# A change to a kernel

A Trainium2 kernel in raw Bass for eight cores. Each change is traced through the code before it is run; then its result is given, and at the end why.

## The inputs

From the reference program:

~~~python
kernel_name = 'mk_recurrent_d1_jaxref_1024_cfa0e4'
def setup_inputs(seed: int = 0):
    np.random.seed(seed)
    _w = jnp.asarray
    def _L0_attn_setup():
        import jax, jax.numpy as jnp
        import numpy as np
        N_HEADS = 16
        WINDOW = 128
        EPS = 1e-06
        NEG_INF = -1e+30
        def _l2norm(t):
            n = jnp.sqrt(jnp.sum(t * t, axis=-1, keepdims=True))
            return t / jnp.maximum(n, EPS)
        key = jax.random.key(seed)
        ks = jax.random.split(key, 5)
        B, T, D = (2, 2048, 1024)
        scale = 1.0 / np.sqrt(D)
        return {'x': jax.random.normal(ks[0], (B, T, D), dtype=jnp.float32), 'Wq': jax.random.normal(ks[1], (D, D), dtype=jnp.float32) * scale, 'Wk': jax.random.normal(ks[2], (D, D), dtype=jnp.float32) * scale, 'Wv': jax.random.normal(ks[3], (D, D), dtype=jnp.float32) * scale, 'Wo': jax.random.normal(ks[4], (D, D), dtype=jnp.float32) * scale}
    _L0_attn_in = _L0_attn_setup()
    def _L0_ffn_setup():
        import jax, jax.numpy as jnp
        import numpy as np
        DIM = 1024
        HIDDEN = 3072
        SCALE = 1.0 / 127.0
        def _dequant(w_int, dtype):
            return w_int.astype(dtype) * jnp.asarray(SCALE, dtype)
        key = jax.random.key(seed)
        k_x, k_g, k_u, k_d = jax.random.split(key, 4)
        x = jax.random.normal(k_x, (4, 2048, DIM), dtype=jnp.float32)
        w_gate = jax.random.randint(k_g, (HIDDEN, DIM), -127, 128, dtype=jnp.int32)
        w_up = jax.random.randint(k_u, (HIDDEN, DIM), -127, 128, dtype=jnp.int32)
        w_down = jax.random.randint(k_d, (DIM, HIDDEN), -127, 128, dtype=jnp.int32)
        return {'x': x, 'w_gate': w_gate, 'w_up': w_up, 'w_down': w_down}
    _L0_ffn_in = _L0_ffn_setup()
    _d = {
        "L0_attn_x": _L0_attn_in["x"],
        "L0_attn_Wq": _L0_attn_in["Wq"],
        "L0_attn_Wk": _L0_attn_in["Wk"],
        "L0_attn_Wv": _L0_attn_in["Wv"],
        "L0_attn_Wo": _L0_attn_in["Wo"],
        "L0_ffn_w_gate": _L0_ffn_in["w_gate"],
        "L0_ffn_w_up": _L0_ffn_in["w_up"],
        "L0_ffn_w_down": _L0_ffn_in["w_down"],
    }
    _x0 = _d["L0_attn_x"]
    _d["L0_attn_x"] = jax.random.normal(jax.random.fold_in(jax.random.key(seed), 1), (32, 2048, 1024), dtype=_x0.dtype)
    del _x0
    return _d
~~~

## The kernel

This version passes the check below. Parts that the changes do not touch are left out, as marked.

~~~python
import numpy as np
import ml_dtypes
import contextlib
import concourse.bass as bass
import concourse.mybir as mybir
from concourse.bass_utils import run_bass_kernel_spmd
F32 = mybir.dt.float32
BF16 = mybir.dt.bfloat16
I32 = mybir.dt.int32
AF = mybir.ActivationFunctionType
ALU = mybir.AluOpType
AX = mybir.AxisListType
B, T, D, H, HD, WIN, FF = 32, 2048, 1024, 16, 64, 128, 3072
NCORES = 8
SEQ_PER_CORE = B // NCORES
NT = 512
TILES_PER_SEQ = T // NT
NTILES = SEQ_PER_CORE * TILES_PER_SEQ
LAST = NTILES - 1
TCN = NT // 128
DCN = D // 128
HCN = FF // 128
EPS_LN = 1e-5
EPS_L2 = 1e-6
C127 = float(np.float32(1.0 / 127.0))
C127SQ = float(np.float32(1.0 / 16129.0))
ATTN_W = ("wq", "wk", "wv", "wo")
def _make_consts():
# ... lines 29 to 39 left out
    return eb.astype(ml_dtypes.bfloat16), np.eye(128, dtype=ml_dtypes.bfloat16)
def pj_n(kind, g, eh, tc):
    at = 4 * eh + tc
    if kind == "q":
        return 16 + 24 * g + at
    at += 8 * (kind == "v")
    return at if g == 0 else 16 + 24 * (g - 1) + 8 + at
def nu_n(kind, g, eh, tc):
    at = 4 * eh + tc
    if kind == "q":
        return 8 + 16 * g + at
    return at if g == 0 else 16 * g + at
def vu_n(g, eh, tc):
    return 8 * g + 4 * eh + tc
def kt_n(kind, g, tc):
    if kind == "q":
        return 4 + 8 * g + tc
    return tc if g == 0 else 8 * g + tc
def two_keys(g, qb):
    return qb < 3 or (g % TILES_PER_SEQ < 3 and g < LAST)
QK_N = {}
for _g in range(NTILES):
    for _qb in range(TCN):
        for _ci in range(2 if two_keys(_g, _qb) else 1):
            QK_N[_g, _qb, _ci] = len(QK_N)
QK_END = [QK_N[g, 3, 1 if two_keys(g, 3) else 0] + 1 for g in range(NTILES)]
def fill_counts(g):
    proj = [1, 2, 1, 1, 2, 1, 1, 1] if g < LAST else [1, 2, 1, 6]
    attn = [3 if two_keys(g, qb) else 2 for qb in range(TCN)]
    return proj, attn
def build_nc():
    nc = bass.Bass("TRN2", target_bir_lowering=False)
    x_in = nc.dram_tensor("x", [SEQ_PER_CORE, T, D], F32, kind="ExternalInput").ap()
    w_in = {}
    for nm, shp, dt in [("wq", [D, D], F32), ("wk", [D, D], F32),
# ... lines 75 to 77 left out
        w_in[nm] = nc.dram_tensor(nm, shp, dt, kind="ExternalInput").ap()
    eb_in = nc.dram_tensor("eb", [2, 128, H * 128], BF16, kind="ExternalInput").ap()
    id_in = nc.dram_tensor("ident", [128, 128], BF16, kind="ExternalInput").ap()
    out = nc.dram_tensor("out", [SEQ_PER_CORE, T, D], F32, kind="ExternalOutput").ap()
    wT = {nm: nc.dram_tensor(nm + "T_s", [2, 128, 4096], BF16, kind="Internal").ap()
          for nm in ATTN_W}
    for nm in ("wg", "wu", "wd"):
        wT[nm] = nc.dram_tensor(nm + "T_s", [24, 128, 1024], BF16, kind="Internal").ap()
    def x_rows(g):
        s1, j1 = divmod(g, TILES_PER_SEQ)
        return x_in[s1, NT * j1:NT * (j1 + 1), :].rearrange("(tc tp) d -> tp tc d", tp=128)
    def out_rows(g, tc):
        s1, j1 = divmod(g, TILES_PER_SEQ)
        r0 = NT * j1 + 128 * tc
        return out[s1, r0:r0 + 128, :]
    with contextlib.ExitStack() as stack:
        def sb(name, shape, dt):
            return stack.enter_context(nc.sbuf_tensor(name, shape, dt))
        def ps(name, shape, dt):
            return stack.enter_context(nc.psum_tensor(name, shape, dt))
        def mk(name):
            return stack.enter_context(nc.semaphore(name))
        XL = sb("XL", [128, 4096], F32)
        XE = sb("XE", [128, 4096], F32)
        XN = [sb(f"XN{i}", [128, 4096], BF16) for i in range(2)]
        TM = sb("TM", [128, 4096], BF16)
        QF = sb("QF", [128, 4096], BF16)
        KF = [sb(f"KF{i}", [128, 4096], BF16) for i in range(2)]
        VP = [sb(f"VP{i}", [128, 4160], BF16) for i in range(2)]
        PT = sb("PT", [128, 4096], BF16)
        SBS = sb("SBS", [128, 4096], BF16)
        HID = sb("HID", [128, 12288], BF16)
        GBUF = sb("GBUF", [128, 1024], F32)
        AOF = sb("AOF", [128, 1024], BF16)
        SQ = sb("SQ", [128, 1024], F32)
        TSC = sb("TSC", [128, 1024], BF16)
        EB = sb("EB", [128, 4096], BF16)
        IDT = sb("IDT", [128, 128], BF16)
        CST = sb("CST", [128, 4], F32)
        STAT = sb("STAT", [128, 256], F32)
        WA = [sb(f"WA{i}", [128, 4096], BF16) for i in range(3)]
        WGU = [sb(f"WGU{i}", [128, 3072], BF16) for i in range(3)]
        WD = [sb(f"WD{i}", [128, 2048], BF16) for i in range(2)]
        psA = ps("psA", [128, 2048], F32)
        psB = ps("psB", [128, 2048], F32)
        def st(c, w=1):
            return STAT[:, c:c + w]
        def bank(b):
            return (psA if b < 4 else psB)[:, 512 * (b % 4):512 * (b % 4) + 512]
        LNS4, LNSS4, LNM4, LNMSQ4, LNV4, LNR4, LNMR4 = (4 * i for i in range(7))
        RZ0 = 160
        def gu_slot(i):
            return WGU[(i % 9) // 3][:, 1024 * (i % 3):1024 * (i % 3) + 1024]
        def wd_slot(hc2):
            return (WD[0][:, :], WD[1][:, :], WA[2][:, 0:2048], WA[2][:, 2048:4096])[hc2 % 4]
        def pin_attn(i):
            return (WD[0][:, 0:1024], WD[1][:, 0:1024], QF[:, 0:1024], QF[:, 1024:2048],
                    QF[:, 2048:3072], QF[:, 3072:4096])[i % 6]
        def pin_wd(i):
            return (WGU[0][:, 0:1536], WGU[1][:, 0:1536], WGU[2][:, 0:1536],
                    PT[:, 0:1536], PT[:, 2048:3584])[i % 5]
        def pin_gu(i):
            i %= 8
            return (WD[i][:, 0:1024] if i < 2 else
                    HID[:, 1024 * (i - 2):1024 * (i - 1)])
        eb_ld, id_ld, x_ld, xe_ld = mk("eb_ld"), mk("id_ld"), mk("x_ld"), mk("xe_ld")
        pina_ld = [mk(f"pina_ld{i}") for i in range(6)]
        pinw_ld = [mk(f"pinw_ld{i}") for i in range(5)]
        ping_ld = [mk(f"ping_ld{i}") for i in range(8)]
        wa_ld = [mk(f"wa_ld{i}") for i in range(3)]
        gu_ld = [mk(f"gu_ld{i}") for i in range(9)]
        wd_ld = [mk(f"wd_ld{i}") for i in range(4)]
        wT_st = {(nm, eh): mk(f"{nm}{eh}T_st") for nm in ATTN_W for eh in range(2)}
        wd_st = mk("wd_st")
        gu_st = [mk(f"gu_st{i}") for i in range(3)]
        out_st = mk("out_st")
        pa_done, pw_done, pg_done = mk("pa_done"), mk("pw_done"), mk("pg_done")
        xt_done, pj_done, kt_done = mk("xt_done"), mk("pj_done"), mk("kt_done")
        qk_even = mk("qk_even")
        qk_done, av_done, at_done = mk("qk_done"), mk("av_done"), mk("at_done")
        wo_done, ga_done, up_done, dn_done = mk("wo_done"), mk("ga_done"), mk("up_done"), mk("dn_done")
        pa_ev, pw_ev, pg_ev = mk("pa_ev"), mk("pw_ev"), mk("pg_ev")
        lnst, lnsq, lnap = mk("lnst"), mk("lnsq"), mk("lnap")
        xn_ev, sq_done, rt_done, kt_ev, v_ev = (mk("xn_ev"), mk("sq_done"), mk("rt_done"),
                                               mk("kt_ev"), mk("v_ev"))
        ex_done, ao_ev, s_ev, sil_done, gs_done = (mk("ex_done"), mk("ao_ev"), mk("s_ev"),
                                                  mk("sil_done"), mk("gs_done"))
        cst_done, ones_done = mk("cst_done"), mk("ones_done")
        lnrc, lnad, red_done, nrm_step, nrm_done = (mk("lnrc"), mk("lnad"), mk("red_done"),
                                                   mk("nrm_step"), mk("nrm_done"))
        em_done, rz_done, an_done, hid_done = (mk("em_done"), mk("rz_done"), mk("an_done"),
                                              mk("hid_done"))
        sg_done, ax_done = mk("sg_done"), mk("ax_done")
        ln_step = mk("ln_step")
        def pe_program(t):
            holder = {}
            def take(b):
                if b in holder:
                    t.wait_ge(*holder.pop(b))
            def xn_transpose(g):
                for tc in range(TCN):
                    t.wait_ge(lnad, 4 * g + tc + 1)
                    take(tc)
                    bc = bank(tc).bitcast(BF16)
                    for dc in range(DCN):
                        i = t.transpose(bc[:, 128 * dc:128 * dc + 128],
                                        TM[:, 1024 * tc + 128 * dc:1024 * tc + 128 * dc + 128],
                                        IDT[:, :])
                    i.then_inc(xt_done, 1)
                    holder[tc] = (xn_ev, 4 * g + tc + 1)
            def project(kind, g, eh, slot, load_n):
                t.wait_ge(wa_ld[slot], 16 * load_n)
                for tc in range(TCN):
                    t.wait_ge(xn_ev, 4 * g + tc + 1)
                    take(tc)
                    for dc in range(DCN):
# ... lines 194 to 197 left out
                    i.then_inc(pj_done, 1)
                    holder[tc] = ((v_ev, vu_n(g, eh, tc) + 1) if kind == "v" else
                                  (nrm_done, nu_n(kind, g, eh, tc) + 1))
            def qk_transpose(kind, g):
                for tc in range(TCN):
                    t.wait_ge(nrm_done, nu_n(kind, g, 1, tc) + 1)
                    take(tc)
                    bc = bank(tc).bitcast(BF16)
                    for ec in range(DCN):
                        i = t.transpose(bc[:, 128 * ec:128 * ec + 128],
                                        TM[:, 1024 * tc + 128 * ec:1024 * tc + 128 * ec + 128],
                                        IDT[:, :])
                    i.then_inc(kt_done, 1)
                    holder[tc] = (kt_ev, kt_n(kind, g, tc) + 1)
            def ffn_unit(g, hc):
                f = HCN * g + hc
# ... lines 214 to 232 left out
            def prep_gu(n):
                for j in range(3):
                    i = 3 * n + j
                    t.wait_ge(ping_ld[i % 8], 16 * (i // 8 + 1))
                    take(4 + j)
                    bc = bank(4 + j).bitcast(BF16)
                    src = pin_gu(i)
                    for c in range(8):
                        m = t.transpose(bc[:, 128 * c:128 * c + 128],
                                        src[:, 128 * c:128 * c + 128], IDT[:, :])
                    m.then_inc(pg_done, 1)
                    holder[4 + j] = (pg_ev, i + 1)
            def attend(g, qb, fill):
                n_ci = 2 if two_keys(g, qb) else 1
                for ci in range(n_ci):
                    kc = qb + ci
                    kf, kcc = (KF[g % 2], kc) if kc < TCN else (KF[(g + 1) % 2], 0)
                    if ci == 0 and qb == 0:
                        t.wait_ge(kt_ev, kt_n("q", g, 3) + 1)
                    if kc == TCN:
                        t.wait_ge(kt_ev, kt_n("k", g + 1, 3) + 1)
                    for b in range(4):
                        take(b)
# ... lines 256 to 269 left out
                    fill(1)
                t.wait_ge(v_ev, vu_n(g, 1, 3) + 1)
                if qb + n_ci > TCN:
                    t.wait_ge(v_ev, vu_n(g + 1, 1, 3) + 1)
                for b in range(4):
                    t.wait_ge(em_done, 4 * QK_N[g, qb, n_ci - 1] + b + 1)
                    take(b)
                    for h in range(4 * b, 4 * b + 4):
                        for ci in range(n_ci):
                            kc = qb + ci
                            vp, vcc = (VP[g % 2], kc) if kc < TCN else (VP[(g + 1) % 2], 0)
                            i = t.matmul(psA[:, 128 * h:128 * h + 65],
                                         PT[:, 2048 * ci + 128 * h:2048 * ci + 128 * h + 128],
# ... lines 283 to 297 left out
                for half in range(2):
                    n = 8 * g + 2 * qb + half
                    if qb == 0:
                        t.wait_ge(wa_ld[1 + half], 16 * ((4 + half if g < LAST else 3) + 3 * g))
                    take(2 + half)
                    for ec in range(DCN):
# ... lines 304 to 308 left out
            def down(g):
                for b in range(8):
                    take(b)
                for hc2 in range(12):
# ... lines 313 to 316 left out
                    for j in range(2):
                        hc = 2 * hc2 + j
                        for tc in range(TCN):
                            for dh in range(2):
                                i = t.matmul(bank(2 * tc + dh),
# ... lines 322 to 346 left out
            for i in range(16):
# ... lines 348 to 358 left out
                holder[b0 + 1] = (pw_ev, i + 1)
            for g in range(NTILES):
                at = [0]
                def fill(n):
                    for _ in range(n):
                        if g == 0 and at[0] < 16:
                            prep_gu(at[0])
                        elif g > 0 and at[0] < HCN:
                            ffn_unit(g, at[0])
                        at[0] += 1
# ... lines 369 to 374 left out
                fill(proj[2])
                if g < LAST:
                    project("k", g + 1, 0, 2, 3 + 3 * g)
                    fill(proj[3])
# ... lines 379 to 386 left out
                else:
                    fill(proj[3])
                for qb in range(TCN):
                    attend(g, qb, fill)
                if g == 0:
                    fill(16 - at[0])
                    for hc in range(HCN):
                        ffn_unit(0, hc)
                else:
                    fill(HCN - at[0])
                if g + 2 < NTILES:
                    xn_transpose(g + 2)
                down(g)
        def act_program(a):
            def ln_stats(g, tc):
                if tc == 0:
                    a.wait_ge(x_ld, 16 * (g + 1))
                xsl = XL[:, 1024 * tc:1024 * tc + 1024]
                if g > 2 and tc == 0:
                    a.wait_ge(ax_done, 4 * (g - 2))
                if g > 0 and tc == 0:
                    a.wait_ge(ln_step, 6 * g)
                a.activation(GBUF[:, :], xsl, AF.Copy, accum_out=st(LNS4 + tc)).then_inc(lnst, 1)
                a.wait_ge(lnst, 8 * g + 2 * tc + 1)
                a.activation(GBUF[:, :], xsl, AF.Square, accum_out=st(LNSS4 + tc)).then_inc(lnst, 1)
                a.wait_ge(lnst, 8 * g + 2 * tc + 2)
            def ln_root(g):
                a.wait_ge(ln_step, 6 * g + 5)
                if g > 0:
                    a.wait_ge(lnap, 4 * g)
                a.activation(st(LNR4, 4), st(LNV4, 4), AF.Sqrt).then_inc(lnsq, 1)
            def ln_apply(g):
                a.wait_ge(lnrc, g + 1)
                for tc in range(TCN):
                    if g == 1:
                        a.wait_ge(xt_done, tc + 1)
                    elif g > 1:
                        a.wait_ge(at_done, 4 * (g - 2) + tc + 1)
                    a.activation(TM[:, 1024 * tc:1024 * tc + 1024],
                                 XL[:, 1024 * tc:1024 * tc + 1024], AF.Copy,
                                 scale=st(LNR4 + tc)).then_inc(lnap, 1)
            def xn_evict(g):
                for tc in range(TCN):
                    a.wait_ge(xt_done, 4 * g + tc + 1)
                    a.copy(XN[g % 2][:, :].rearrange("p (dc t) -> p dc t", dc=DCN)
                           [:, :, 128 * tc:128 * tc + 128],
                           bank(tc).bitcast(BF16).rearrange("p (dc t) -> p dc t", dc=DCN)
                           ).then_inc(xn_ev, 1)
            def norm_half(kind, g, eh):
                for tc in range(TCN):
                    u = nu_n(kind, g, eh, tc)
                    r = 2 * tc + eh
                    sqo = 512 * (tc % 2)
                    a.wait_ge(pj_done, pj_n(kind, g, eh, tc) + 1)
                    if u > 1:
                        a.wait_ge(red_done, u - 1)
                    a.activation(SQ[:, sqo:sqo + 512], bank(tc), AF.Square).then_inc(sq_done, 1)
                    a.wait_ge(red_done, u + 1)
                    a.activation(st(40 + 16 * r, 8), st(32 + 16 * r, 8), AF.Sqrt
                                 ).then_inc(rt_done, 1)
            def qk_evict(kind, g):
                dst = QF if kind == "q" else KF[g % 2]
                for tc in range(TCN):
                    a.wait_ge(kt_done, kt_n(kind, g, tc) + 1)
                    if kind == "q" and g > 0 and tc == 0:
                        a.wait_ge(qk_done, QK_END[g - 1])
                    a.copy(dst[:, :].rearrange("p (ec t) -> p ec t", ec=DCN)
                           [:, :, 128 * tc:128 * tc + 128],
                           bank(tc).bitcast(BF16).rearrange("p (ec t) -> p ec t", ec=DCN)
                           ).then_inc(kt_ev, 1)
            def v_evict(g, eh):
                for tc in range(TCN):
                    a.wait_ge(pj_done, pj_n("v", g, eh, tc) + 1)
                    if g < 2 and eh == 0 and tc == 0:
                        a.wait_ge(ones_done, g + 1)
                    if g > 1 and eh == 0 and tc == 0:
                        a.wait_ge(av_done, 16 * (g - 1))
                    a.copy(VP[g % 2][:, :].rearrange("p (kc h c) -> p kc h c", kc=4, c=65)
                           [:, tc, 8 * eh:8 * eh + 8, 0:64],
                           bank(tc).rearrange("p (h c) -> p h c", h=8)).then_inc(v_ev, 1)
            def ffn_unit(g, hc):
                f = HCN * g + hc
                o = 512 * (hc % 2)
                a.wait_ge(ga_done, f + 1)
                if f > 1:
                    a.wait_ge(hid_done, f - 1)
                a.activation(TSC[:, o:o + 512], bank(4 + hc % 2), AF.Silu, scale=CST[:, 1:2]
                             ).then_inc(sil_done, 1)
            def prep_gu(n):
                stg = WGU[(16 + n) % 3]
                if n > 2:
                    a.wait_ge(gu_st[(16 + n) % 3], 48 * (n // 3))
                for j in range(3):
                    a.wait_ge(pg_done, 3 * n + j + 1)
                    a.copy(stg[:, :].rearrange("p (dc q) -> p dc q", q=384)
                           [:, :, 128 * j:128 * j + 128],
                           bank(4 + j).bitcast(BF16).rearrange("p (dc q) -> p dc q", dc=8)
                           ).then_inc(pg_ev, 1)
            def attend(g, qb, fill):
                n_ci = 2 if two_keys(g, qb) else 1
                for ci in range(n_ci):
                    n = QK_N[g, qb, ci]
                    if n > 0:
                        a.wait_ge(ex_done, 4 * n)
                    a.activation(st(200), CST[:, 0:1], AF.Exp)
                    a.wait_ge(qk_done, n + 1)
                    for b in range(4):
                        if 4 * g + qb > 0:
                            a.wait_ge(av_done, 4 * (4 * g + qb - 1) + b + 1)
                        o = 2048 * ci + 512 * b
                        a.activation(PT[:, o:o + 512], bank(b), AF.Exp).then_inc(ex_done, 1)
                    fill(1)
                fill(1)
                a.wait_ge(at_done, 4 * g + qb + 1)
                if 4 * g + qb > 0:
                    a.wait_ge(wo_done, 2 * (4 * g + qb))
                a.copy(AOF[:, :], bank(0).bitcast(BF16)).then_inc(ao_ev, 1)
                for half in range(2):
                    a.wait_ge(wo_done, 8 * g + 2 * qb + half + 1)
                    if g > 0:
                        a.wait_ge(sg_done, 4 * (g - 1) + qb + 1)
                    o = 1024 * qb + 512 * half
                    a.copy(SBS[:, o:o + 512], bank(2 + half)).then_inc(s_ev, 1)
            a.wait_ge(cst_done, 4)
            for g in range(2):
                for tc in range(TCN):
                    ln_stats(g, tc)
                ln_root(g)
                ln_apply(g)
                xn_evict(g)
            for i in range(32):
                j, r = divmod(i, 4)
                a.wait_ge(pa_done, i + 1)
                if j > 2 and r == 0:
                    a.wait_ge(wT_st[ATTN_W[(j - 3) // 2], (j - 3) % 2], 16)
                a.copy(WA[j % 3][:, :].rearrange("p (dc q) -> p dc q", q=512)
                       [:, :, 128 * r:128 * r + 128],
                       bank(r).bitcast(BF16).rearrange("p (dc q) -> p dc q", dc=8)
                       ).then_inc(pa_ev, 1)
            norm_half("k", 0, 0)
            norm_half("k", 0, 1)
            qk_evict("k", 0)
            v_evict(0, 0)
# ... lines 530 to 540 left out
            for g in range(NTILES):
                at = [0]
                def fill(n):
                    for _ in range(n):
                        if g == 0 and at[0] < 16:
                            prep_gu(at[0])
                        elif g > 0 and at[0] < HCN:
                            ffn_unit(g, at[0])
                        at[0] += 1
                proj, _attn = fill_counts(g)
                norm_half("q", g, 0)
                fill(proj[0])
                norm_half("q", g, 1)
                fill(proj[1])
                qk_evict("q", g)
                fill(proj[2])
                if g + 2 < NTILES:
                    ln_stats(g + 2, 0)
                    ln_stats(g + 2, 1)
                if g < LAST:
                    norm_half("k", g + 1, 0)
                    fill(proj[3])
                    norm_half("k", g + 1, 1)
                    fill(proj[4])
                    qk_evict("k", g + 1)
                    fill(proj[5])
                    v_evict(g + 1, 0)
                    fill(proj[6])
                    v_evict(g + 1, 1)
                    fill(proj[7])
                else:
                    fill(proj[3])
                if g + 2 < NTILES:
                    ln_stats(g + 2, 2)
                    ln_stats(g + 2, 3)
                    ln_root(g + 2)
                for qb in range(TCN):
                    attend(g, qb, fill)
                if g + 2 < NTILES:
                    ln_apply(g + 2)
                if g == 0:
                    fill(16 - at[0])
                    for hc in range(HCN):
                        ffn_unit(0, hc)
                else:
                    fill(HCN - at[0])
                if g + 2 < NTILES:
                    xn_evict(g + 2)
                a.wait_ge(dn_done, 12 * g + 12)
                for tc in range(TCN):
                    if 4 * g + tc > 0:
                        a.wait_ge(ax_done, 4 * g + tc)
                    for hh in range(2):
                        a.activation(GBUF[:, 512 * hh:512 * hh + 512], bank(2 * tc + hh),
                                     AF.Silu, scale=CST[:, 2:3]).then_inc(gs_done, 1)
        def dve_program(v):
            step = [0]
            def ln_recip(g):
                v.wait_ge(lnsq, g + 1)
                v.reciprocal(st(LNR4, 4), st(LNR4, 4)).then_inc(lnrc, 1)
            def ln_add(g):
                v.wait_ge(ln_step, 6 * g + 6)
                for tc in range(TCN):
                    v.wait_ge(lnap, 4 * g + tc + 1)
                    v.tensor_tensor(TM[:, 1024 * tc:1024 * tc + 1024],
                                    TM[:, 1024 * tc:1024 * tc + 1024],
                                    st(LNMR4 + tc).broadcast_to([128, 1024]), ALU.add
                                    ).then_inc(lnad, 1)
            def norm_half(kind, g, eh):
                for tc in range(TCN):
                    u = nu_n(kind, g, eh, tc)
                    r = 2 * tc + eh
                    ss, n8 = st(32 + 16 * r, 8), st(40 + 16 * r, 8)
                    sqo = 512 * (tc % 2)
                    v.wait_ge(sq_done, u + 1)
                    v.tensor_reduce(ss.rearrange("p (h u) -> p h u", u=1),
                                    SQ[:, sqo:sqo + 512].rearrange("p (h c) -> p h c", h=8),
                                    AX.X, ALU.add).then_inc(red_done, 1)
                    v.wait_ge(rt_done, u + 1)
                    v.tensor_scalar_max(n8, n8, EPS_L2).then_inc(nrm_step, 1)
                    step[0] += 1
                    v.wait_ge(nrm_step, step[0])
                    v.reciprocal(n8, n8).then_inc(nrm_step, 1)
                    step[0] += 1
                    v.wait_ge(nrm_step, step[0])
                    if kind == "k" and g == 0:
                        v.wait_ge(xt_done, 4 + tc + 1)
                    elif kind == "k":
                        v.wait_ge(kt_done, kt_n("q", g - 1, tc) + 1)
                    elif g == 0:
                        v.wait_ge(kt_done, kt_n("k", 0, tc) + 1)
                    elif g < LAST:
                        v.wait_ge(xt_done, 4 * (g + 1) + tc + 1)
                    else:
                        v.wait_ge(at_done, 4 * (g - 1) + tc + 1)
                    o = 1024 * tc + 512 * eh
                    v.tensor_tensor(TM[:, o:o + 512].rearrange("p (h c) -> p h c", h=8),
                                    bank(tc).rearrange("p (h c) -> p h c", h=8),
                                    n8.unsqueeze(2).broadcast_to([128, 8, 64]), ALU.mult
                                    ).then_inc(nrm_done, 1)
            def ffn_unit(g, hc):
                f = HCN * g + hc
                o = 512 * (hc % 2)
                v.wait_ge(up_done, f + 1)
                v.wait_ge(sil_done, f + 1)
                if g > 0:
                    v.wait_ge(dn_done, 12 * (g - 1) + hc // 2 + 1)
                v.tensor_tensor(HID[:, 512 * hc:512 * hc + 512], bank(6 + hc % 2),
                                TSC[:, o:o + 512], ALU.mult).then_inc(hid_done, 1)
            def attend(g, qb, fill):
                n_ci = 2 if two_keys(g, qb) else 1
                a_n = 4 * g + qb
                for ci in range(n_ci):
                    n = QK_N[g, qb, ci]
                    for b in range(4):
                        o = 2048 * ci + 512 * b
                        v.wait_ge(ex_done, 4 * n + b + 1)
                        v.tensor_tensor(PT[:, o:o + 512], PT[:, o:o + 512], EB[:, o:o + 512],
                                        ALU.mult).then_inc(em_done, 1)
                    fill(1)
                v.wait_ge(av_done, 4 * a_n + 4)
                rz = st(RZ0, 16)
                if a_n > 0:
                    v.wait_ge(an_done, a_n)
                v.reciprocal(rz.rearrange("p (h u) -> p h u", u=1),
                             psA[:, :].rearrange("p (h c) -> p h c", h=16)[:, :, 64:65]
                             ).then_inc(rz_done, 1)
                v.wait_ge(rz_done, a_n + 1)
                if g < LAST:
                    v.wait_ge(kt_done, kt_n("k", g + 1, qb) + 1)
                else:
                    v.wait_ge(kt_done, kt_n("q", g, qb) + 1)
                v.tensor_tensor(TM[:, 1024 * qb:1024 * qb + 1024].rearrange(
                                    "p (h c) -> p h c", h=16),
                                psA[:, :].rearrange("p (h c) -> p h c", h=16)[:, :, 0:64],
                                rz.unsqueeze(2).broadcast_to([128, 16, 64]), ALU.mult
                                ).then_inc(an_done, 1)
                fill(1)
            v.memset(CST[:, 0:1], EPS_LN).then_inc(cst_done, 1)
            v.memset(CST[:, 1:2], C127).then_inc(cst_done, 1)
            v.memset(CST[:, 2:3], C127SQ).then_inc(cst_done, 1)
            v.memset(CST[:, 3:4], -0.5).then_inc(cst_done, 1)
            for i in range(2):
                v.memset(VP[i][:, :].rearrange("p (kc h c) -> p kc h c", kc=4, c=65)
                         [:, :, :, 64:65], 1.0).then_inc(ones_done, 1)
            for g in range(2):
                ln_recip(g)
                ln_add(g)
            norm_half("k", 0, 0)
            norm_half("k", 0, 1)
            v.wait_ge(eb_ld, 16)
            for g in range(NTILES):
                at = [0]
                def fill(n):
                    for _ in range(n):
                        if g > 0 and at[0] < HCN:
                            ffn_unit(g, at[0])
                        at[0] += 1
                proj, _attn = fill_counts(g)
                norm_half("q", g, 0)
                fill(proj[0])
                norm_half("q", g, 1)
                fill(proj[1])
                fill(proj[2])
                if g < LAST:
                    norm_half("k", g + 1, 0)
                    fill(proj[3])
                    norm_half("k", g + 1, 1)
                    fill(proj[4] + proj[5] + proj[6] + proj[7])
                else:
                    fill(proj[3])
                if g + 2 < NTILES:
                    ln_recip(g + 2)
                for qb in range(TCN):
                    attend(g, qb, fill)
                if g + 2 < NTILES:
                    ln_add(g + 2)
                if g == 0:
                    v.wait_ge(pg_done, 48)
                    v.wait_ge(wd_st, 16 * 24)
                    for hc in range(HCN):
                        ffn_unit(0, hc)
                else:
                    fill(HCN - at[0])
                for tc in range(TCN):
                    n = 4 * g + tc
                    v.wait_ge(gs_done, 2 * n + 2)
# ... lines 728 to 736 left out
        def sp_program(s):
            def load_wa(nm, eh, slot):
                s.dma_start(WA[slot][:, :], wT[nm][eh]).then_inc(wa_ld[slot], 16)
            def load_gu(g, hc):
                f = HCN * g + hc
                if 2 * f >= 9:
                    i = 2 * f - 9
                    s.wait_ge(up_done if i % 2 else ga_done, i // 2 + 1)
                s.dma_start(gu_slot(2 * f), wT["wg"][hc]).then_inc(gu_ld[2 * f % 9], 16)
                if 2 * f + 1 >= 9:
                    i = 2 * f + 1 - 9
                    s.wait_ge(up_done if i % 2 else ga_done, i // 2 + 1)
                s.dma_start(gu_slot(2 * f + 1), wT["wu"][hc]).then_inc(gu_ld[(2 * f + 1) % 9], 16)
            def load_wd(g, hc2):
                d = 12 * g + hc2
                if hc2 in (2, 3):
                    s.wait_ge(wo_done, 8 * g + 8)
                elif d >= 4:
                    s.wait_ge(dn_done, d - 3)
                else:
                    s.wait_ge(pg_done, 48)
                s.dma_start(wd_slot(hc2).rearrange("p (i q) -> p i q", i=2),
                            wT["wd"][2 * hc2:2 * hc2 + 2].rearrange("i p q -> p i q")
                            ).then_inc(wd_ld[hc2 % 4], 16)
            def prep_gu(n):
                q8, nm = n // 2, ("wg", "wu")[n % 2]
                s.wait_ge(pg_ev, 3 * n + 3)
                stg = WGU[(16 + n) % 3]
                for j in range(3):
                    s.dma_start(wT[nm][3 * q8 + j].rearrange("p (dc e) -> p dc e", dc=8),
                                stg[:, :].rearrange("p (dc j e) -> p j dc e", j=3, e=128)[:, j]
                                ).then_inc(gu_st[(16 + n) % 3], 16)
# ... lines 769 to 771 left out
            for j in range(8):
                nm, eh = ATTN_W[j // 2], j % 2
                s.wait_ge(pa_ev, 4 * j + 4)
                s.dma_start(wT[nm][eh], WA[j % 3][:, :]).then_inc(wT_st[nm, eh], 16)
            for nm in ATTN_W:
                s.wait_ge(wT_st[nm, 0], 16)
# ... lines 778 to 791 left out
            load_wa("wq", 1, 1)
            for g in range(NTILES):
                at = [0]
                def fill(n):
                    for _ in range(n):
                        if g == 0 and at[0] < 16:
                            prep_gu(at[0])
                        elif g > 0 and at[0] + 2 < HCN:
                            load_gu(g, at[0] + 2)
                        at[0] += 1
# ... lines 802 to 805 left out
                fill(proj[0] + proj[1] + proj[2])
                if g < LAST:
                    if g == 0:
                        s.wait_ge(pj_done, pj_n("v", 0, 1, 3) + 1)
# ... lines 810 to 832 left out
                fill(sum(attn))
                if g < LAST:
                    s.wait_ge(wo_done, 8 * g + 7)
                    load_wa("wq", 1, 1)
# ... lines 837 to 840 left out
                    for hc in range(HCN):
                        load_gu(0, hc)
                else:
                    fill(HCN - at[0])
                if g == 0:
                    s.wait_ge(wd_st, 16 * 24)
                for hc2 in range(12):
                    load_wd(g, hc2)
        def gp_program(gp):
            def load_x(g):
                if g > 0:
                    gp.wait_ge(lnap, 4 * g)
                gp.dma_start(XL[:, :].rearrange("p (tc d) -> p tc d", tc=TCN), x_rows(g)
                             ).then_inc(x_ld, 16)
            def ln_mean_var(g):
                gp.wait_ge(lnst, 8 * g + 8)
                n = 6 * g
                gp.tensor_scalar_mul(st(LNM4, 4), st(LNS4, 4), -1.0 / D).then_inc(ln_step, 1)
                gp.wait_ge(ln_step, n + 1)
                gp.tensor_mul(st(LNMSQ4, 4), st(LNM4, 4), st(LNM4, 4)).then_inc(ln_step, 1)
                gp.wait_ge(ln_step, n + 2)
                gp.tensor_scalar_mul(st(LNV4, 4), st(LNSS4, 4), 1.0 / D).then_inc(ln_step, 1)
                gp.wait_ge(ln_step, n + 3)
                gp.tensor_sub(st(LNV4, 4), st(LNV4, 4), st(LNMSQ4, 4)).then_inc(ln_step, 1)
                gp.wait_ge(ln_step, n + 4)
                gp.tensor_scalar_add(st(LNV4, 4), st(LNV4, 4), EPS_LN).then_inc(ln_step, 1)
            def ln_shift(g):
                gp.wait_ge(lnrc, g + 1)
                if g > 0:
                    gp.wait_ge(lnad, 4 * g)
                gp.tensor_mul(st(LNMR4, 4), st(LNM4, 4), st(LNR4, 4)).then_inc(ln_step, 1)
            load_x(0)
            for g in range(2):
                ln_mean_var(g)
                ln_shift(g)
                load_x(g + 1)
            for i in range(32):
                j, r = divmod(i, 4)
                if i >= 6:
                    gp.wait_ge(pa_done, i - 5)
                r0 = 512 * (j % 2) + 128 * r
                gp.dma_start(pin_attn(i), w_in[ATTN_W[j // 2]][r0:r0 + 128, :]
                             ).then_inc(pina_ld[i % 6], 16)
            for i in range(16):
                half, r = divmod(i, 8)
                if i >= 5:
                    gp.wait_ge(pw_done, i - 4)
                gp.dma_start(pin_wd(i), w_in["wd"][128 * r:128 * r + 128,
                                                   1536 * half:1536 * half + 1536]
                             ).then_inc(pinw_ld[i % 5], 16)
            for g in range(NTILES):
                if g > 0:
                    gp.wait_ge(out_st, 64 * g)
                gp.dma_start(XE[:, :].rearrange("p (tc d) -> p tc d", tc=TCN), x_rows(g)
                             ).then_inc(xe_ld, 16)
                if g == 0:
                    for i in range(48):
                        n, j = divmod(i, 3)
                        q8, nm = n // 2, ("wg", "wu")[n % 2]
                        if i == 0:
                            gp.wait_ge(pa_done, 32)
                        if i == 2:
                            gp.wait_ge(wd_st, 16 * 24)
                        if i >= 8:
                            gp.wait_ge(pg_done, i - 7)
                        gp.dma_start(pin_gu(i), w_in[nm][384 * q8 + 128 * j:
                                                         384 * q8 + 128 * j + 128, :]
                                     ).then_inc(ping_ld[i % 8], 16)
                        if i == 29:
                            ln_mean_var(2)
                            ln_shift(2)
                elif g + 2 < NTILES:
                    ln_mean_var(g + 2)
                    ln_shift(g + 2)
                if g + 3 < NTILES:
                    load_x(g + 3)
                for tc in range(TCN):
                    gp.wait_ge(ax_done, 4 * g + tc + 1)
                    gp.dma_start(out_rows(g, tc), XE[:, 1024 * tc:1024 * tc + 1024]
                                 ).then_inc(out_st, 16)
            gp.wait_ge(out_st, 64 * NTILES)
        with nc.Block() as block:
            @block.tensor
            def _(t):
                pe_program(t)
            @block.scalar
            def _(a):
                act_program(a)
            @block.vector
            def _(v):
                dve_program(v)
            @block.sync
            def _(s):
                sp_program(s)
            @block.gpsimd
            def _(gp):
                gp_program(gp)
    return nc
_EB_NP, _ID_NP = None, None
def kernel(**inputs):
    global _EB_NP, _ID_NP
    if _EB_NP is None:
        _EB_NP, _ID_NP = _make_consts()
# ... lines 944 to 963 left out
~~~

## The check

Each version is built for the chip and then run in the instruction-level simulator with its race detector on. The run must end, and the outputs must be finite and agree with the reference within bounds. A version can fail by a data race, a semaphore race, a deadlock, NaN or inf, wrong values, a read of memory that it has not written, or a refusal by the build. The simulator fills memory that was never written with NaN and refuses most reads of bytes that still belong to an earlier tile.

## Change 1, to the kernel above

~~~diff
--- before.py
+++ after.py
@@ -115,6 +115,7 @@
         IDT = sb("IDT", [128, 128], BF16)
         CST = sb("CST", [128, 4], F32)
         STAT = sb("STAT", [128, 256], F32)
+        HALF = sb("HALF", [128, 8], F32)
         WA = [sb(f"WA{i}", [128, 4096], BF16) for i in range(3)]
         WGU = [sb(f"WGU{i}", [128, 3072], BF16) for i in range(3)]
         WD = [sb(f"WD{i}", [128, 2048], BF16) for i in range(2)]
@@ -157,18 +158,16 @@
         qk_done, av_done, at_done = mk("qk_done"), mk("av_done"), mk("at_done")
         wo_done, ga_done, up_done, dn_done = mk("wo_done"), mk("ga_done"), mk("up_done"), mk("dn_done")
         pa_ev, pw_ev, pg_ev = mk("pa_ev"), mk("pw_ev"), mk("pg_ev")
-        lnst, lnsq, lnap = mk("lnst"), mk("lnsq"), mk("lnap")
-        xn_ev, sq_done, rt_done, kt_ev, v_ev = (mk("xn_ev"), mk("sq_done"), mk("rt_done"),
-                                               mk("kt_ev"), mk("v_ev"))
+        lnst, lnap = mk("lnst"), mk("lnap")
+        xn_ev, sq_done, kt_ev, v_ev = mk("xn_ev"), mk("sq_done"), mk("kt_ev"), mk("v_ev")
         ex_done, ao_ev, s_ev, sil_done, gs_done = (mk("ex_done"), mk("ao_ev"), mk("s_ev"),
                                                   mk("sil_done"), mk("gs_done"))
         cst_done, ones_done = mk("cst_done"), mk("ones_done")
-        lnrc, lnad, red_done, nrm_step, nrm_done = (mk("lnrc"), mk("lnad"), mk("red_done"),
-                                                   mk("nrm_step"), mk("nrm_done"))
+        lnad, red_done, nrm_done = mk("lnad"), mk("red_done"), mk("nrm_done")
         em_done, rz_done, an_done, hid_done = (mk("em_done"), mk("rz_done"), mk("an_done"),
                                               mk("hid_done"))
         sg_done, ax_done = mk("sg_done"), mk("ax_done")
-        ln_step = mk("ln_step")
+        ln_step, rt_done = mk("ln_step"), mk("rt_done")
         def pe_program(t):
             holder = {}
             def take(b):
@@ -405,18 +404,13 @@
                 if g > 2 and tc == 0:
                     a.wait_ge(ax_done, 4 * (g - 2))
                 if g > 0 and tc == 0:
-                    a.wait_ge(ln_step, 6 * g)
+                    a.wait_ge(ln_step, 7 * g)
                 a.activation(GBUF[:, :], xsl, AF.Copy, accum_out=st(LNS4 + tc)).then_inc(lnst, 1)
                 a.wait_ge(lnst, 8 * g + 2 * tc + 1)
                 a.activation(GBUF[:, :], xsl, AF.Square, accum_out=st(LNSS4 + tc)).then_inc(lnst, 1)
                 a.wait_ge(lnst, 8 * g + 2 * tc + 2)
-            def ln_root(g):
-                a.wait_ge(ln_step, 6 * g + 5)
-                if g > 0:
-                    a.wait_ge(lnap, 4 * g)
-                a.activation(st(LNR4, 4), st(LNV4, 4), AF.Sqrt).then_inc(lnsq, 1)
             def ln_apply(g):
-                a.wait_ge(lnrc, g + 1)
+                a.wait_ge(ln_step, 7 * g + 7)
                 for tc in range(TCN):
                     if g == 1:
                         a.wait_ge(xt_done, tc + 1)
@@ -441,9 +435,6 @@
                     if u > 1:
                         a.wait_ge(red_done, u - 1)
                     a.activation(SQ[:, sqo:sqo + 512], bank(tc), AF.Square).then_inc(sq_done, 1)
-                    a.wait_ge(red_done, u + 1)
-                    a.activation(st(40 + 16 * r, 8), st(32 + 16 * r, 8), AF.Sqrt
-                                 ).then_inc(rt_done, 1)
             def qk_evict(kind, g):
                 dst = QF if kind == "q" else KF[g % 2]
                 for tc in range(TCN):
@@ -511,7 +502,6 @@
             for g in range(2):
                 for tc in range(TCN):
                     ln_stats(g, tc)
-                ln_root(g)
                 ln_apply(g)
                 xn_evict(g)
             for i in range(32):
@@ -573,7 +563,6 @@
                 if g + 2 < NTILES:
                     ln_stats(g + 2, 2)
                     ln_stats(g + 2, 3)
-                    ln_root(g + 2)
                 for qb in range(TCN):
                     attend(g, qb, fill)
                 if g + 2 < NTILES:
@@ -594,12 +583,8 @@
                         a.activation(GBUF[:, 512 * hh:512 * hh + 512], bank(2 * tc + hh),
                                      AF.Silu, scale=CST[:, 2:3]).then_inc(gs_done, 1)
         def dve_program(v):
-            step = [0]
-            def ln_recip(g):
-                v.wait_ge(lnsq, g + 1)
-                v.reciprocal(st(LNR4, 4), st(LNR4, 4)).then_inc(lnrc, 1)
             def ln_add(g):
-                v.wait_ge(ln_step, 6 * g + 6)
+                v.wait_ge(ln_step, 7 * g + 7)
                 for tc in range(TCN):
                     v.wait_ge(lnap, 4 * g + tc + 1)
                     v.tensor_tensor(TM[:, 1024 * tc:1024 * tc + 1024],
@@ -616,13 +601,7 @@
                     v.tensor_reduce(ss.rearrange("p (h u) -> p h u", u=1),
                                     SQ[:, sqo:sqo + 512].rearrange("p (h c) -> p h c", h=8),
                                     AX.X, ALU.add).then_inc(red_done, 1)
-                    v.wait_ge(rt_done, u + 1)
-                    v.tensor_scalar_max(n8, n8, EPS_L2).then_inc(nrm_step, 1)
-                    step[0] += 1
-                    v.wait_ge(nrm_step, step[0])
-                    v.reciprocal(n8, n8).then_inc(nrm_step, 1)
-                    step[0] += 1
-                    v.wait_ge(nrm_step, step[0])
+                    v.wait_ge(rt_done, 2 * u + 2)
                     if kind == "k" and g == 0:
                         v.wait_ge(xt_done, 4 + tc + 1)
                     elif kind == "k":
@@ -680,11 +659,11 @@
             v.memset(CST[:, 1:2], C127).then_inc(cst_done, 1)
             v.memset(CST[:, 2:3], C127SQ).then_inc(cst_done, 1)
             v.memset(CST[:, 3:4], -0.5).then_inc(cst_done, 1)
+            v.memset(HALF[:, :], -0.5).then_inc(cst_done, 1)
             for i in range(2):
                 v.memset(VP[i][:, :].rearrange("p (kc h c) -> p kc h c", kc=4, c=65)
                          [:, :, :, 64:65], 1.0).then_inc(ones_done, 1)
             for g in range(2):
-                ln_recip(g)
                 ln_add(g)
             norm_half("k", 0, 0)
             norm_half("k", 0, 1)
@@ -709,8 +688,6 @@
                     fill(proj[4] + proj[5] + proj[6] + proj[7])
                 else:
                     fill(proj[3])
-                if g + 2 < NTILES:
-                    ln_recip(g + 2)
                 for qb in range(TCN):
                     attend(g, qb, fill)
                 if g + 2 < NTILES:
@@ -852,9 +829,9 @@
                     gp.wait_ge(lnap, 4 * g)
                 gp.dma_start(XL[:, :].rearrange("p (tc d) -> p tc d", tc=TCN), x_rows(g)
                              ).then_inc(x_ld, 16)
-            def ln_mean_var(g):
+            def ln_scale_shift(g):
                 gp.wait_ge(lnst, 8 * g + 8)
-                n = 6 * g
+                n = 7 * g
                 gp.tensor_scalar_mul(st(LNM4, 4), st(LNS4, 4), -1.0 / D).then_inc(ln_step, 1)
                 gp.wait_ge(ln_step, n + 1)
                 gp.tensor_mul(st(LNMSQ4, 4), st(LNM4, 4), st(LNM4, 4)).then_inc(ln_step, 1)
@@ -864,15 +841,29 @@
                 gp.tensor_sub(st(LNV4, 4), st(LNV4, 4), st(LNMSQ4, 4)).then_inc(ln_step, 1)
                 gp.wait_ge(ln_step, n + 4)
                 gp.tensor_scalar_add(st(LNV4, 4), st(LNV4, 4), EPS_LN).then_inc(ln_step, 1)
-            def ln_shift(g):
-                gp.wait_ge(lnrc, g + 1)
+                gp.wait_ge(ln_step, n + 5)
                 if g > 0:
+                    gp.wait_ge(lnap, 4 * g)
                     gp.wait_ge(lnad, 4 * g)
+                gp.tensor_tensor(st(LNR4, 4), st(LNV4, 4), HALF[:, 0:4], ALU.pow
+                                 ).then_inc(ln_step, 1)
+                gp.wait_ge(ln_step, n + 6)
                 gp.tensor_mul(st(LNMR4, 4), st(LNM4, 4), st(LNR4, 4)).then_inc(ln_step, 1)
+            def norm_half(kind, g, eh):
+                for tc in range(TCN):
+                    u = nu_n(kind, g, eh, tc)
+                    r = 2 * tc + eh
+                    ss, n8 = st(32 + 16 * r, 8), st(40 + 16 * r, 8)
+                    gp.wait_ge(red_done, u + 1)
+                    if u > 7:
+                        gp.wait_ge(nrm_done, u - 7)
+                    gp.tensor_scalar_max(n8, ss, EPS_L2 * EPS_L2).then_inc(rt_done, 1)
+                    gp.wait_ge(rt_done, 2 * u + 1)
+                    gp.tensor_tensor(n8, n8, HALF[:, :], ALU.pow).then_inc(rt_done, 1)
+            gp.wait_ge(cst_done, 5)
             load_x(0)
             for g in range(2):
-                ln_mean_var(g)
-                ln_shift(g)
+                ln_scale_shift(g)
                 load_x(g + 1)
             for i in range(32):
                 j, r = divmod(i, 4)
@@ -888,6 +879,8 @@
                 gp.dma_start(pin_wd(i), w_in["wd"][128 * r:128 * r + 128,
                                                    1536 * half:1536 * half + 1536]
                              ).then_inc(pinw_ld[i % 5], 16)
+            norm_half("k", 0, 0)
+            norm_half("k", 0, 1)
             for g in range(NTILES):
                 if g > 0:
                     gp.wait_ge(out_st, 64 * g)
@@ -906,12 +899,24 @@
                         gp.dma_start(pin_gu(i), w_in[nm][384 * q8 + 128 * j:
                                                          384 * q8 + 128 * j + 128, :]
                                      ).then_inc(ping_ld[i % 8], 16)
+                        if i == 2:
+                            norm_half("q", 0, 0)
+                        if i == 8:
+                            norm_half("q", 0, 1)
+                        if i == 14:
+                            norm_half("k", 1, 0)
+                        if i == 20:
+                            norm_half("k", 1, 1)
                         if i == 29:
-                            ln_mean_var(2)
-                            ln_shift(2)
-                elif g + 2 < NTILES:
-                    ln_mean_var(g + 2)
-                    ln_shift(g + 2)
+                            ln_scale_shift(2)
+                else:
+                    norm_half("q", g, 0)
+                    norm_half("q", g, 1)
+                    if g < LAST:
+                        norm_half("k", g + 1, 0)
+                        norm_half("k", g + 1, 1)
+                    if g + 2 < NTILES:
+                        ln_scale_shift(g + 2)
                 if g + 3 < NTILES:
                     load_x(g + 3)
                 for tc in range(TCN):
~~~

### Trace

1. The diff, hunk by hunk.
   - `HALF = sb("HALF", [128, 8], F32)`: a new SBUF tensor, 32 bytes per partition.
   - Semaphores `lnsq`, `lnrc` and `nrm_step` go. `rt_done` keeps its name.
   - ACT `ln_stats` waits `7 * g` instead of `6 * g`. `ln_root` goes. `ln_apply` waits `ln_step` 7g+7.
   - ACT `norm_half` loses its `red_done` wait and its Sqrt. The three `ln_root` calls' sites go.
   - DVE `ln_recip` goes, and `ln_add` waits 7g+7. `norm_half` loses its max and reciprocal and waits `rt_done` 2u+2.
   - DVE gains `v.memset(HALF[:, :], -0.5)`, a fifth `cst_done` increment.
   - Pool `ln_scale_shift` has seven steps, with a pow into LNR4.
   - Pool gains `norm_half` (max, then pow, into `n8`) and `gp.wait_ge(cst_done, 5)`.
   - Pool calls: k0 after the `pin_wd` loop; q0 and k1 inside the 48-load loop at i = 2, 8, 14, 20; q g and k g+1 in later trips.

2. HALF: who writes it before the first read? DVE's memset is its fifth instruction, and Pool waits `cst_done` 5 before anything else. ACT's `a.wait_ge(cst_done, 4)` is still met after the first four memsets; ACT does not read HALF. Closed.

3. Operands. Every new Pool operand is SBUF (`STAT`, `HALF`), fp32, [128,4] or [128,8], so the Trainium skill's ban on PSUM for GpSimd is not touched. The Trainium skill does not say whether Pool's ALU takes pow. That stays a small open risk for the build.

4. `ln_step` counts. For g = 0 the steps give 1 to 5, then the pow 6, then the LNMR4 multiply 7. `ln_apply(0)` and `ln_add(0)` wait 7. `ln_stats(1, 0)` waits 7, and for g = 15 it waits 105 = 7·15. Pool's own chain waits n+1 to n+6 between dependent steps. LNR4 is overwritten only after `lnap` 4g, and LNMR4 only after `lnad` 4g. LNM4 for g+1 is rewritten after `lnst` 8(g+1)+8, which ACT reaches only after `ln_step` 7(g+1). Closed.

5. The norm slots. Is `n8` overwritten while DVE reads it? Unit u has r = 2tc+eh, and units come in blocks of eight, so u-8 is the previous owner. `if u > 7: gp.wait_ge(nrm_done, u - 7)` means u-8 has finished: u = 8 waits 1, u = 16 waits 9. `ss` is rewritten by DVE only after it passed `rt_done` 2(u-8)+2. Max to pow within a unit is held by `rt_done` 2u+1. Can max of u+1 fill the wait 2u+2? It waits `red_done` u+2, and DVE issues that reduce after passing 2u+2. It cannot.

6. ACT's removed waits. SQ halves alternate by tc, with u and tc of equal parity; `red_done` u-1 covers the reduce of u-2, which read the same half. `bank(tc)` stays held until `nrm_done`, and DVE's multiply follows `sq_done` u+1, so ACT's Square has finished. Closed without the removed wait.

7. Does the new place of Pool's k0 work allow progress? Pool runs a single program in order: `load_x`, two `ln_scale_shift`, the 32 `pin_attn` loads, then the 16 `pin_wd` loads, and only then `norm_half("k", 0, 0)`. Within the `pin_wd` loop: `if i >= 5: gp.wait_ge(pw_done, i - 4)`. Trip 5 waits `pw_done` 1; the last, i = 15, waits `pw_done` 11. So no `rt_done` increment exists until eleven wd prep units have passed PE.

8. What can PE and ACT do meanwhile? DVE, in its prologue, runs `norm_half("k", 0, 0)`: unit 0 reduces, raising `red_done` to 1, then waits `rt_done` 2. Pool has not issued it, so `nrm_done` stays 0.
   - ACT, after the 32 `WA` copies, runs both `norm_half("k", ...)` and then `qk_evict("k", 0)`, which waits `kt_done` 1. In `norm_half`, unit 2 waits `red_done` 1 and can pass; unit 3 waits `red_done` 2, which DVE reaches only after unit 0. ACT therefore stops at unit 3 already.
   - Before the change, ACT supplied `rt_done` itself, so this chain needed nothing from Pool.

9. Can `pw_done` reach 11 while ACT stands there? The body of PE's wd loop is partly left out, as is PE's code before it. The printed end `holder[b0 + 1] = (pw_ev, i + 1)` shows that each unit takes at least the pair of banks b0 and b0+1 and that their reuse waits on `pw_ev`. With eight banks, at most four units fit before a `pw_ev` is needed; eleven are required.
   - Who increments `pw_ev`? Pool's program is printed whole and has none. DVE's prologue is printed whole and has none; its left-out lines lie in the main loop's tail, after the block at `rt_done`. SP's left-out lines are DMA issue code, and a store of a stage cannot read PSUM. ACT's left-out lines 530 to 540 stand after `v_evict(0, 0)`, hence after the point where ACT is stopped.
   - So `pw_ev` remains 0 and `pw_done` can be at most 4, whatever PE's unseen order.

10. PE's likely order tightens this. `project("k", 0, ...)` must come before the loop over g: lines 369 to 374 are only six lines, and q's project calls, transposes and fills need that space. If k's transposes stand before the wd loop, `qk_transpose` waits `nrm_done` 5 and PE never starts wd prep at all; Pool then stops at i = 5. If they stand later, Pool stops at i = 9 at the latest, which needs `pw_done` 5. In both cases the cycle closes: Pool waits PE for `pw_done`, PE waits ACT or DVE (`pw_ev` or `nrm_done`), and DVE waits Pool for `rt_done` 2.

11. The remaining Pool calls, briefly. `ln_scale_shift(2)` after load 29 needs `lnst` 24. ACT gets there after `prep_gu(0)` to `prep_gu(9)`, thirty loads, items 0 to 29, all issued by then. That place has enough loads ahead of it. It is not reached here.

12. Weighing. The slot reuse, counts and bank holds are sound, and pow's legality is unsettled. The circular wait over k0's normalisation is certain on every schedule, with no timing in it: Pool's only `rt_done` work is queued behind loads that need later stages of PE and ACT. No data race was found ahead of it. The forecast is a run that stops early with DVE at `rt_done` 2, Pool in the `pin_wd` loop and ACT in `norm_half("k", 0, 0)`.

Verdict before the run: it deadlocks (chance of passing: 4 in 100).

### Result

The version deadlocked.

~~~text
DeadlockException: Deadlock detected!
simulate(): machine quiescent with 5 timeline(s) still parked — deadlock:
  Core 0: DVE waits for PL, PL waits for PE, PE waits for DVE.
  Core 0: DVE is stuck at I-30691 (EventSemaphore, just before kernel.py:616): rt_done (Sem192) is 0 and must be >= 2. PL I-37731 (TensorScalarPtr, kernel.py:860) would add 1, but comes 23 instructions after I-37708, where PL is stuck; 511 more instructions would add to it.
  Core 0: PL is stuck at I-37708 (EventSemaphore, just before kernel.py:879): pw_done (Sem153) is 0 and must be >= 1. PE I-662 (Matmult, kernel.py:354) would add 1, but comes 176 instructions after I-486, where PE is stuck; 15 more instructions would add to it.
  Core 0: PE is stuck at I-486 (EventSemaphore, just before kernel.py:193): nrm_done (Sem184) is 0 and must be >= 1. DVE I-30693 (TensorTensor, kernel.py:616) would add 1, but comes 2 instructions after I-30691, where DVE is stuck; 255 more instructions would add to it.
  Core 0: ACT is stuck at I-25437 (EventSemaphore, just before kernel.py:437): red_done (Sem183) is 1 and must be >= 2. DVE I-30695 (TensorReduce, kernel.py:601) would add 1, but comes 4 instructions after I-30691, where DVE is stuck; 254 more instructions would add to it.
  Core 0: SP is stuck at I-35354 (EventSemaphore, just before kernel.py:764): pw_ev (Sem167) is 0 and must be >= 8. ACT I-25477 (TensorCopy, kernel.py:527) would add 1, but comes 40 instructions after I-25437, where ACT is stuck; 15 more instructions would add to it.
~~~

## Trying a fix

Step 7 found it: Pool's `pw_done` wait, at 0 for 1, precedes its k0 `norm_half`. DVE needs `rt_done` 2; PE needs `nrm_done` 1. The repair must issue both k0 calls after `pin_attn`, before `pin_wd`, whose trip 5 already needs PE past k0.

~~~diff
--- before.py
+++ after.py
@@ -873,4 +873,6 @@
                 gp.dma_start(pin_attn(i), w_in[ATTN_W[j // 2]][r0:r0 + 128, :]
                              ).then_inc(pina_ld[i % 6], 16)
+            norm_half("k", 0, 0)
+            norm_half("k", 0, 1)
             for i in range(16):
                 half, r = divmod(i, 8)
@@ -880,6 +882,4 @@
                                                    1536 * half:1536 * half + 1536]
                              ).then_inc(pinw_ld[i % 5], 16)
-            norm_half("k", 0, 0)
-            norm_half("k", 0, 1)
             for g in range(NTILES):
                 if g > 0:
~~~

The k0 units need only attention weights, whose loads are already issued, so the cycle opens. Counts and buffers stay unchanged. The later calls become reachable: loads up to 2, 8, 14 and 20 cover the gate items that PE likely consumes before each norm half, and load 29 covers the ten preparations before `lnst` 24. The main risk is a hidden dependence in left-out PE lines, or a fault in the newly reached trips; both look small. Chance of passing: 88 in 100.

The patched version passed the check.

The run confirms that the moved k0 calls cure the deadlock and that the later Pool calls are reached without a reported fault; the patched version was not run on a chip. "The k0 units need only attention weights" is too narrow: `project` also waits `xn_ev`. The forecast's account of gate items rests partly on left-out PE lines. The patch gives up issuing the first five `pin_wd` loads ahead of k0's normalisation. "Must issue" them "before `pin_wd`" is too strict: trips 0 to 4 have no `pw_done` wait, so by the printed code the k0 calls need only stand before the wait of trip 5.

## Why change 1 failed

The deciding rule comes from code and message: an increment must not be queued behind a wait that needs it. In the starting kernel ACT's Sqrt supplied `rt_done` and DVE did the max and reciprocal, so Pool's in-order queue stood outside this chain. A chip would hang too, since the Trainium skill's page on debugging hangs names unsatisfiable semaphore waits as a cause.

The trace in hindsight. The trace's forecast of a deadlock was right. Steps 7 and 8 decided it, and they hold.

Step 1, "The three `ln_root` calls' sites go": there are two call sites, in the `range(2)` loop and `ln_root(g + 2)`, plus the definition.

Step 10, "`qk_transpose` waits `nrm_done` 5 and PE never starts wd prep": PE never starts it, but it stops earlier, in `project`, at `nrm_done` 1.

Step 10's order of PE's calls was inferred around left-out lines; the message settles that k's projection precedes the wd work, so Pool stopped at i = 5. Step 9's account of SP's unseen lines was a guess; the message has ACT raising `pw_ev`. The patched version settles step 3's doubt about pow for build and simulator. The trace named no second fault, and the run showed none.

To carry over. When work that feeds another engine moves onto an in-order queue, list every wait ahead of its first increment there and follow each one back to see whether it needs that increment.
